# A change to a kernel

A Trainium2 kernel in raw Bass. Each change is traced through the code before it is run; then its result is given, and at the end why.

## The inputs

From the reference program:

~~~python
kernel_name = 'mk_gps_d2_gnn_r8_df8da5'
~~~

The reference program's inputs, by name, type and shape:

~~~text
x: float32 [1250, 512]
src: int32 [20000]
dst: int32 [20000]
L0_gnn_Wl0: float32 [512, 512]
L0_gnn_bl0: float32 [512]
L0_gnn_Wr0: float32 [512, 512]
L0_gnn_Wl1: float32 [512, 512]
L0_gnn_bl1: float32 [512]
L0_gnn_Wr1: float32 [512, 512]
L0_mix_w_qkv: float32 [1536, 512]
L0_mix_w_proj: float32 [512, 512]
L0_mix_b_proj: float32 [512]
L0_mix_w_q: float32 [8, 64]
L0_mix_w_k: float32 [8, 64]
L0_ffn_Wr: float32 [512, 8]
L0_ffn_br: float32 [8]
L0_ffn_W1: float32 [8, 512, 256]
L0_ffn_b1: float32 [8, 256]
L0_ffn_W2: float32 [8, 256, 512]
L0_ffn_b2: float32 [8, 512]
L1_gnn_t_emb: float32 [256]
L1_gnn_W: float32 [512, 512]
L1_gnn_b: float32 [512]
L1_gnn_Wt: float32 [256, 512]
L1_gnn_bt: float32 [512]
L1_mix_Wq: float32 [512, 512]
L1_mix_bq: float32 [512]
L1_mix_Wk: float32 [512, 512]
L1_mix_bk: float32 [512]
L1_mix_Wv: float32 [512, 512]
L1_mix_bv: float32 [512]
L1_mix_Wo: float32 [512, 512]
L1_mix_bo: float32 [512]
L1_mix_gamma: float32 [512]
L1_mix_beta: float32 [512]
L1_ffn_gate_w: float32 [64, 512]
L1_ffn_gate_b: float32 [64]
L1_ffn_w1: float32 [64, 512, 256]
L1_ffn_w3: float32 [64, 512, 256]
L1_ffn_w2: float32 [64, 256, 512]
~~~

## The kernel

This version passes the check below. Parts that the changes do not touch are left out, as marked.

~~~python
from contextlib import ExitStack
import concourse.bass as bass
from concourse import mybir
F32 = mybir.dt.float32
F16 = mybir.dt.float16
BF16 = mybir.dt.bfloat16
I32 = mybir.dt.int32
U32 = mybir.dt.uint32
ALU = mybir.AluOpType
ACT = mybir.ActivationFunctionType
AX = mybir.AxisListType
N, D, EDGES = 1250, 512, 20000
NP = 125
NT = N // NP
KD = D // 128
EC = 125
CPR = 2
# ... lines 18 to 24 left out
NBASE = 64
CH = [(0, 500), (500, 500), (1000, 250)]
# ... lines 27 to 35 stand in the diff
E0, H0 = 8, 256
E1, H1N = 64, 256
GROUPS, GSIZE, TOPG = 8, 8, 4
CAP = 1024
ROUTE_SCALE = 2.5
BANKS = 8
SB = 128
WSETS = 4
BLOCKS0 = 24
BLOCKS1 = 150
# ... lines 46 to 50 left out
class Products:
    def __init__(self):
        self.at, self.order, self.count = {}, [], {"act": 0, "dve": 0}
# ... lines 54 to 57 left out
    def add(self, key, consumer):
        self.count[consumer] += 1
        self.at[key] = (len(self.order), consumer, self.count[consumer])
        self.order.append(key)
        b = self.ring[self.turnof % len(self.ring)]
        self.turnof += 1
        self.banks[key], self.previous[key] = b, self.latest.get(b)
        self.latest[b] = key
    def bank(self, key):
        return self.banks[key]
    def done(self, key):
        return self.at[key][0] + 1
    def used(self, key):
        return self.at[key][1:]
    def before(self, key):
        return self.previous[key]
# ... lines 74 to 80 stand in the diff
        self.parts = 6 if gated else 3
# ... lines 82 to 89 stand in the diff
        self.onehot_made = sem(name + "_onehot_made")
        self.index_found = sem(name + "_index_found")
# ... lines 92 to 136 left out
def plan_products():
    pr = Products()
# ... lines 139 to 148 left out
    for key in (("wmix", 0), ("wmix", 1), ("top",), ("wmix", 2), ("spread",), ("wmix", 3)):
# ... lines 150 to 162 left out
    for c, (t0, t1) in enumerate(TC):
# ... lines 164 to 173 left out
    for j in range(KD * NC):
        pr.add(("norm", *divmod(j, NC)), "dve")
        pr.add(("agg2", *divmod(j, NC)), "act")
        if j == 1:
# ... lines 178 to 195 stand in the diff
               wq, wqt, wk, wkt, wv, wprojt, bproj, wr, br, w1e, b1e, w2e, b2e, zeros_d,
               wg, bg, wt, bt, wq1, wk1, bk1, wv1, bv1, wo1, bo1, gamma, beta,
               gwt, gb, w1, w3, w2, xf0_d, y0_d, xf_d, out):
    pr = plan_products()
    with ExitStack() as ctx:
        def sb(name, shape, dt=F32):
            return ctx.enter_context(nc.sbuf_tensor(name, shape, dt))
        def sem(name):
            return ctx.enter_context(nc.semaphore(name))
        X = sb("X", [128, NT, D])
        XN = sb("XN", [128, NT, D])
        XNT = sb("XNT", [128, KD, N])
        AT = sb("AT", [128, NT * N])
        T1 = sb("T1", [128, KD * N])
        T2 = sb("T2", [128, NT * D])
        H1 = sb("H1", [128, NT * KD * 129])
        WW = sb("W", [128, 4 * KD * D])
        W = [WW[:, i * KD * D:(i + 1) * KD * D] for i in range(4)]
        SM = sb("SM", [128, 3 * D])
        ident = sb("ident", [128, 128])
# ... lines 216 to 236 left out
        w4 = [w.rearrange("p (k d) -> p k d", k=KD) for w in W]
# ... lines 238 to 253 left out
        key = xflat[0:EC, 4420:4744]
# ... lines 255 to 288 left out
        lane = cols[:, 36:40]
        C_BL0, C_WQ, C_WK, C_BQ, C_TE = 0, 1, 2, 3, 4
        product_done = sem("product_done")
        act_used = sem("act_used")
        dve_used = sem("dve_used")
# ... lines 294 to 309 left out
        dstep = sem("dstep")
        var_ready, std_ready, xn_ready = sem("var_ready"), sem("std_ready"), sem("xn_ready")
        L = {}
# ... lines 313 to 317 left out
        def brow(v, n=NP):
            return v.rearrange("(a d) -> a d", a=1).to_broadcast([n, v.shape[0]])
        def wview(v):
# ... lines 321 to 327 stand in the diff
        second_zero, merged = sem("second_zero"), sem("merged")
        rows_out, rows0_out = sem("rows_out"), sem("rows0_out")
        x_ready = sem("x_ready")
        z_ready, xb_ready, xg_ready = sem("z_ready"), sem("xb_ready"), sem("xg_ready")
        gcnb_ready = sem("gcnb_ready")
        u_ready, ug_ready, gates_in, gates_split = sem("u_ready"), sem("ug_ready"), sem("gates_in"), sem("gates_split")
# ... lines 334 to 343 stand in the diff
        iota8 = sb("iota8", [NP, 8])
        def pair_of(at, width):
# ... lines 346 to 354 stand in the diff
            t, o = at
            take_ = []
            for width in (blocks, blocks, blocks, blocks, experts, experts, experts, experts, experts, experts, 12):
                take_.append(t[:, o:o + width])
                o += width
            r0b, idxf, gates, ex, cum, nload, nblk, cuma, cumb, junk, bcols = take_
            return dict(r0b=r0b[0:NP], idxf=idxf, gates=gates, expert_of=ex[0:1].bitcast(I32),
                        cum_i=cum[0:1].bitcast(I32), nload=nload, nblk=nblk, cuma=cuma, cumb=cumb, junk=junk,
                        bcols=bcols)
        def routes_of(v, experts):
            return v.bitcast(BF16).rearrange("p (e t c) -> p e t c", e=experts, t=NT)
        def hot_of(t, at):
            return [t[0:NP, at + 640 * i:at + 640 * (i + 1)].bitcast(BF16).rearrange("p (t s) -> p t s", t=NT)
                    for i in range(2)]
        def small_of(t, at, deep):
            return dict(shifted=[t[0:NP, at + 8 * i:at + 8 * i + 5].bitcast(BF16) for i in range(2)],
                        idxs=[t[:, at + 16 + i:at + 17 + i].bitcast(U32) for i in range(2)],
                        idxt=t[:, at + 18:at + 22],
                        idxg=[t[:, at + 22 + i:at + 23 + i].bitcast(U32) for i in range(deep)])
        m0 = Moe("m0", sem, E0, BLOCKS0, False, wring=WW[:, :].rearrange("p (s f) -> p s f", s=WSETS),
                 hot=hot_of(H1, 512), routes=routes_of(H1[0:NP, 3900:4020], E0), rank=H1[0:NP, 4200:4280],
                 iota128=H1[0:NP, 4280:4344].bitcast(BF16), iota_s=H1[0:NP, 4350:4478], rows=xf0_d,
# ... lines 377 to 383 stand in the diff
        tones = T2[:, 1024:1024 + 250].rearrange("p (k n) -> p k n", k=2)
        gcnb, bkb, bvb = SM[0:NP, 0:512], SM[0:NP, 512:1024], SM[0:NP, 1024:1536]
        btmp = T2[0:NP, 1536:2048]
        kr, qc = xraw, t1c
        aggc = H1[:, 0:KD * N].rearrange("p (k n) -> p k n", k=KD)
# ... lines 389 to 394 left out
        yr = XN[0:NP]
        staged = [W[0][:, 512 * i:512 * (i + 1)] for i in range(4)]
        kvb = W[3][:, 0:512].rearrange("p (k m) -> p k m", k=KD)
        ksb = W[3][:, 512:1024].rearrange("p (k m) -> p k m", k=KD)
        same = W[3][:, 1024:1152]
# ... lines 400 to 416 stand in the diff
            eng.wait_ge(m.table_ready, 1)
            blocks = eng.value_load(m.cum_i[:, m.experts - 1:m.experts], min_val=m.experts,
# ... lines 419 to 425 stand in the diff
            sp.dma_start(rows_i[:, 0, :], src.rearrange("(r e) -> r e", r=ER)).then_inc(edges_in, 16)
            sp.dma_start(ident[:, :], ident_d).then_inc(const_in, 16)
            sp.dma_start(rowno, iota_d[0:ER, N:N + 2]).then_inc(const_in, 16)
            sp.dma_start(iota32, iota_d[0:NP, 0:WD * NT]).then_inc(iota_in, 16)
# ... lines 430 to 449 left out
            for t in range(NT):
                sp.dma_start(X[0:NP, t, :], x[t * NP:(t + 1) * NP, :]).then_inc(x_in[t], 16)
            sp.wait_ge(product_done, pr.done(("agg1", KD - 1, NC - 1)))
            sp.dma_start(bl1b, brow(bl1)).then_inc(L["bl1b"], 16)
            sp.dma_start(bprojb, brow(bproj)).then_inc(L["bprojb"], 16)
            sp.wait_ge(product_done, pr.done(("mix", NT - 1)))
# ... lines 456 to 462 stand in the diff
            def expert(m, e, s):
                if m.gated:
# ... lines 465 to 468 left out
                    last, at = w2, 2048
# ... lines 470 to 519 left out
            sp.wait_ge(product_done, pr.done(("v", NT - 1)))
            sp.dma_start(w4[2], wview(wg)).then_inc(L["wg"], 16)
            sp.dma_start(same, same_d).then_inc(L["same"], 16)
            sp.dma_start(bob, brow(bo1)).then_inc(L["bo"], 16)
            sp.wait_ge(dve_used, pr.used(("v", NT - 1))[1])
# ... lines 525 to 538 stand in the diff
            for t0, t1 in TB:
                for t in range(t0, t1):
                    sp.wait_ge(x_ready, t + 1)
                    store_rows(out, X, t)
                for t in range(t0, t1):
                    sp.wait_ge(xn_ready, 3 * NT + t + 1)
# ... lines 545 to 548 left out
        def _(pool):
# ... lines 550 to 612 left out
            for t in range(NT):
                nc.gpsimd.tensor_tensor(X[0:NP, t, :], X[0:NP, t, :], gcnb, ALU.add).then_inc(xg_ready, 1)
            pool.wait_ge(product_done, pr.done(("agg2", KD - 1, NC - 1)))
            fill_routes(m1)
            pool.wait_ge(L["gamma"], 16)
# ... lines 618 to 624 stand in the diff
                for i in range(3):
                    nc.gpsimd.tensor_copy(parts[i], gate).then_inc(gates_split, 1)
                    if i < 2:
                        pool.wait_ge(gates_split, 5 * b + 2 * i + 1)
                        nc.gpsimd.tensor_tensor(gate, gate, parts[i], ALU.subtract).then_inc(gates_split, 1)
                        pool.wait_ge(gates_split, 5 * b + 2 * i + 2)
# ... lines 631 to 644 left out
        def take(eng, key):
            eng.wait_ge(product_done, pr.done(key))
            return psum[pr.bank(key)]
        @block.scalar
        def _(act):
            root_no, centre_no = [0], [0]
            def roots(t0=0, t1=NT):
                root_no[0] += 1
                act.wait_ge(var_ready, root_no[0])
                nc.scalar.activation(nv[:, 1, t0:t1], nv[:, 0, t0:t1], ACT.Sqrt).then_inc(std_ready, 1)
            def centred():
                centre_no[0] += 1
                act.wait_ge(centre_ready, centre_no[0])
            def centre(to, rows, t, done):
                nc.scalar.activation(to[0:NP, t, :], rows[0:NP, t, :], ACT.Identity, bias=nv[:, 3, t:t + 1],
                                     scale=nv[:, 2, t:t + 1]).then_inc(done, 1)
# ... lines 661 to 700 left out
            def turned_tile(ln, t):
                p = take(act, ("turn", ln, t))
                nc.scalar.activation(XNT[:, :, t * NP:(t + 1) * NP],
                                     p[:, 0:KD * NP].rearrange("p (k n) -> p k n", k=KD), ACT.Copy
                                     ).then_inc(act_used, 1)
# ... lines 706 to 775 left out
            for k in range(KD):
                for c, (c0, cn) in enumerate(CH):
                    p = take(act, ("agg2", k, c))
                    nc.scalar.activation(aggc[:, k, c0:c0 + cn], p[:, 0:cn], ACT.Copy, scale=1 / XSCALE).then_inc(act_used, 1)
                    if 2 <= k * NC + c < 2 + KD:
# ... lines 781 to 811 stand in the diff
            step = [0]
            def link(ins):
                step[0] += 1
                ins.then_inc(dstep, 1)
                dve.wait_ge(dstep, step[0])
# ... lines 817 to 822 left out
            def stats(rows, t):
                stat_done[0] = mark(V.bn_stats(st[:, t, :], rows[:, t, :]))
# ... lines 825 to 863 left out
            def normalize(rows, to):
                for t in range(NT):
# ... lines 866 to 881 stand in the diff
                                ).then_inc(dve_used, 1)
                dve.wait_ge(dve_used, pr.used(("load" + layer,))[1])
# ... lines 884 to 886 left out
                now, then = m.cuma, m.cumb
                for i in range((m.experts - 1).bit_length()):
                    V.tensor_copy(then[:, 0:1 << i], now[:, 0:1 << i])
# ... lines 890 to 906 stand in the diff
                    between()
                dve.wait_ge(routes_filled, (NT + 2) * (1 if m is m0 else 2))
                p = take(dve, ("table" + layer,))
                V.tensor_scalar(m.r0b, p[0:NP, 0:m.blocks], 1.0, None, ALU.add)
                V.tensor_copy(m.expert_of, p[0:1, 256:256 + m.blocks]).then_inc(dve_used, 1)
                dve.wait_ge(dve_used, pr.used(("table" + layer,))[1])
# ... lines 913 to 1216 left out
            for t in range(NT):
# ... lines 1218 to 1226 left out
                dve.wait_ge(dve_used, pr.used(("mix", t))[1])
# ... lines 1228 to 1236 stand in the diff
            dve.wait_ge(dve_used, pr.used(("route0",))[1])
# ... lines 1238 to 1240 left out
            for t in range(NT):
# ... lines 1242 to 1258 stand in the diff
            block_loop(m0)
# ... lines 1260 to 1331 left out
            def mixed(t0, t1):
                for t in range(t0, t1):
                    p = take(dve, ("out", t))
                    dve.wait_ge(xb_ready, t + 1)
                    summed[t] = mark(V.tensor_tensor(yr[:, t, :], p[0:NP, :], XN[0:NP, t, :], ALU.add))
                    dve.wait_ge(dstep, summed[t])
                    dve.sem_inc(dve_used, 1)
                    if t > t0:
# ... lines 1340 to 1372 stand in the diff
                link(V.tensor_tensor(by_tile(sc), by_tile(score[:, wide]),
# ... lines 1374 to 1420 stand in the diff
                link(V.tensor_tensor(by_tile(sel_[:, wide]), by_tile(sel_[:, wide]),
                                     gs.rearrange("p (t a) -> p t a", a=1).to_broadcast([NP, n, E1]), ALU.mult))
            def keep(b):
# ... lines 1424 to 1451 stand in the diff
            mm = nc.tensor.matmul
            pe_big = [None] * NG
            def bank(key):
                before = pr.before(key)
                if before:
                    who, n = pr.used(before)
                    pe.wait_ge(used_sem[who], n)
                return psum[pr.bank(key)]
            def turn(ln, between=None):
# ... lines 1461 to 1473 left out
                def add(half, t, counts, start=False, stop=False):
                    return mm(p[:, 0:cn], half[t][:, k * 128:(k + 1) * 128], counts[:, t, c0:c0 + cn],
                              start=start, stop=stop, skip_group_check=True)
# ... lines 1477 to 1533 left out
            def tile_product(key, terms, width=D, inc=True):
                p = bank(key)
                n = len(terms) * KD
                i = 0
                t = key[-1]
                for a, w in terms:
                    for k in range(KD):
                        last = mm(p[0:NP, 0:width], a[:, k, t * NP:(t + 1) * NP], w[:, k, :], start=(i == 0),
# ... lines 1542 to 1557 stand in the diff
                p = bank(("table" + layer,))
                for at, i in ((0, 2), (256, 0)):
                    for h, width in ((0, 128), (1, m.blocks - 128)):
# ... lines 1561 to 1568 stand in the diff
                    pe.sem_inc(counter, CREDIT)
                pe.wait_ge(m.table_ready, 1)
                if not m.gated:
                    pe.wait_ge(L["b1"], 16)
# ... lines 1573 to 1767 left out
            def route(t):
# ... lines 1769 to 1772 left out
                pe.wait_ge(act_used, pr.used(("turn", 1, t))[1])
# ... lines 1774 to 1777 left out
            turn(1, lambda t: route(t - 4) if t >= 4 else None)
# ... lines 1779 to 1787 stand in the diff
                    turn_tile(2, t)
                pe.wait_ge(L["wq1"], 32)
                pe.wait_ge(act_used, pr.used(("turn", 2, t1 - 1))[1])
# ... lines 1791 to 1817 left out
            for j in range(KD * NC):
# ... lines 1819 to 1831 left out
                elif 2 <= j < 2 + KD:
                    if j == 2:
                        pe.wait_ge(dve_used, pr.used(("kvt",))[1])
                        pe.wait_ge(L["wo"], 16)
                    mm(bank(("joint", j - 2))[:, :], kvb[:, j - 2, :], w4[1][:, j - 2, :], start=True, stop=True
                       ).then_inc(product_done, 1)
# ... lines 1838 to 1874 stand in the diff
    import concourse.bacc as bacc
# ... lines 1876 to 1881 left out
    ident = np.eye(128, dtype=np.float32)
    lane = np.arange(128)
    same = (lane[:, None] // HD == lane[None, :] // HD).astype(np.float32)
    head = (np.arange(D)[:, None] // HD == np.arange(HEADS)[None, :]).astype(np.float32)
    before = (np.arange(NP)[:, None] < np.arange(NP)[None, :]).astype(np.float32)
# ... lines 1887 to 1924 left out
~~~

## The check

Each version is built for the chip and then run in the instruction-level simulator with its race detector on. The run must end, and the outputs must be finite and agree with the reference within bounds. A version can fail by a data race, a semaphore race, a deadlock, NaN or inf, wrong values, a read of memory that it has not written, or a refusal by the build. The simulator fills memory that was never written with NaN and refuses most reads of bytes that still belong to an earlier tile.

## Change 1, to the kernel above

~~~diff
--- before.py
+++ after.py
@@ -27,9 +27,8 @@
 NC = len(CH)
 CG = [(0, 350), (350, 350), (700, 350), (1050, 200)]
 NG = len(CG)
-TB = [(0, 6), (6, NT)]
+TB = [(0, 4), (4, 8), (8, NT)]
 TC = [(c0 // NP, (c0 + cn) // NP) for c0, cn in CH]
-GATE_CH = [[(0, 500), (500, 250)], [(750, 500)]]
 HEADS, HD = 8, 64
 SCALE = HD ** -0.5
 EPS = 1e-5
@@ -74,7 +73,7 @@
 class Moe:
     def __init__(self, name, sem, experts, blocks, gated, wring, hot, routes, rank, iota128, iota_s, rows, sums,
                  r0b, idxf, gates, expert_of, cum_i, nload, nblk, cuma, cumb, junk, bcols, shifted, idxg, idxs, idxt,
-                 route_now, chosen, earlier, xg, ahead, unroll, b1=None, b2=None):
+                 route_now, chosen, small16, xg, ahead, unroll, b1=None, b2=None):
         self.xg, self.ahead, self.unroll, self.deep = xg, ahead, unroll, len(xg)
         self.experts, self.blocks, self.gated = experts, blocks, gated
         self.width = 2 * H1N if gated else H0
@@ -82,8 +81,10 @@
         self.wring, self.hot, self.routes, self.rank = wring, hot, routes, rank
         self.iota128, self.iota_s, self.rows, self.sums, self.b1, self.b2 = iota128, iota_s, rows, sums, b1, b2
         self.r0b, self.idxf, self.gates, self.expert_of, self.cum_i = r0b, idxf, gates, expert_of, cum_i
+        self.bcols16 = bcols[:, 8:10].bitcast(BF16)
         self.nload, self.nblk, self.cuma, self.cumb, self.junk, self.bcols = nload, nblk, cuma, cumb, junk, bcols
-        self.chosen, self.earlier = chosen, earlier
+        self.chosen = chosen
+        self.before_m, self.before16, self.ones16, self.ident16 = small16
         self.route_now, self.shifted, self.idxg, self.idxs, self.idxt = route_now, shifted, idxg, idxs, idxt
         self.weights_arrived = sem(name + "_weights_arrived")
         self.table_ready = sem(name + "_table_ready")
@@ -178,18 +179,27 @@
             pr.add(("kvt",), "dve")
         elif 2 <= j < 2 + KD:
             pr.add(("joint", j - 2), "act")
-    for b, (t0, t1) in enumerate(TB):
+    def turned_and_gated(b):
+        for t in range(*TB[b]):
+            pr.add(("turn", 3, t), "act")
+        pr.add(("gate", b), "act")
+    for t0, t1 in TB[:2]:
         for t in range(t0, t1):
             pr.add(("out", t), "dve")
         for t in range(t0, t1):
             pr.add(("gcn", t), "dve")
-    for b, (t0, t1) in enumerate(TB):
-        for t in range(t0, t1):
-            pr.add(("turn", 3, t), "act")
-        for c in range(len(GATE_CH[b])):
-            pr.add(("gate", b, c), "act")
-        pr.add(("score", b), "act")
-    for key in (("pos", 0), ("load1",), ("pos", 1), ("table1",)):
+    turned_and_gated(0)
+    pr.add(("out", NT - 2), "dve")
+    pr.add(("score", 0), "act")
+    pr.add(("out", NT - 1), "dve")
+    turned_and_gated(1)
+    pr.add(("pos", 0), "dve")
+    pr.add(("gcn", NT - 2), "dve")
+    pr.add(("score", 1), "act")
+    pr.add(("gcn", NT - 1), "dve")
+    turned_and_gated(2)
+    pr.add(("score", 2), "act")
+    for key in (("pos", 1), ("load1",), ("pos", 2), ("table1",)):
         pr.add(key, "dve")
     return pr
 def gps_kernel(nc, x, src, dst, ident_d, same_d, head_d, before_d, iota_d, win_d, cols_d, wl0t, wr0t, wl1t, bl1, wr1t,
@@ -321,7 +331,7 @@
             return v.rearrange("(k p) o -> p k o", p=128)
         names = ["wl0", "wr0", "wl1", "wr1", "wqt", "wq", "cols", "wk", "wkt", "wv", "wproj", "bl1b", "bprojb",
                  "router", "br", "b1", "b2", "iota0", "before0", "wt", "bgb", "btb", "wg",
-                 "wq1", "wk1", "wv1", "bk", "bv", "wo", "bo", "gamma", "beta", "same", "gw", "gb", "before", "outs"]
+                 "wq1", "wk1", "wv1", "bk", "bv", "wo", "bo", "gamma", "beta", "same", "gw", "gb", "before", "iota1", "outs"]
         for n_ in names:
             load_sem(n_)
         m0_done = sem("m0_done")
@@ -334,10 +344,9 @@
         exp_ready, map_ready = sem("exp_ready"), sem("map_ready")
         soft_in, soft_out = sem("soft_in"), sem("soft_out")
         q_in, q_ready = sem("q_in"), sem("q_ready")
-        mask_ready = sem("mask_ready")
         routes_filled, norm0_ready = sem("routes_filled"), sem("norm0_ready")
         stage = sem("stage")
-        S_Z, S_MASK0, S_TABLE0, S_LAST, S_TABLE1 = 1, 2, 3, 4, 6
+        S_Z, S_MASK0, S_TABLE0, S_LAST, S_TABLE1 = 1, 2, 3, 4, 7
         routerw = SM[:, 1280:1312].rearrange("p (k e) -> p k e", k=KD)
         r0 = [H1[0:NP, i * 80:(i + 1) * 80].rearrange("p (t e) -> p t e", t=NT) for i in range(6)]
         brb = H1[0:NP, 480:488]
@@ -346,9 +355,9 @@
             return [T1[:, at + i * width:at + (i + 1) * width] for i in range(2)]
         xg, xt_, ysb = pair_of(0, D), pair_of(1024, D), pair_of(2048, D)
         sgb, hrb, htb = pair_of(3072, H1N), pair_of(3584, H1N), pair_of(4096, H1N)
-        before_m = T1[0:NP, 4620:4620 + NP]
-        before16 = T1[0:NP, 4745:4808].bitcast(BF16)[:, 0:NP]
-        ones16 = T1[0:NP, 4808:4809].bitcast(BF16)[:, 0:1]
+        def small16_of(t, at):
+            return (t[0:NP, at:at + NP], t[0:NP, at + 125:at + 188].bitcast(BF16)[:, 0:NP],
+                    t[0:NP, at + 188:at + 189].bitcast(BF16)[:, 0:1], t[:, at + 189:at + 253].bitcast(BF16))
         ones_row = ones[0:1, 0:1].to_broadcast([1, 128])
         B_H, B_X, B_TH, B_IDX, B_Y = [0, 1], [2, 3], 4, 5, [6, 7]
         def tables(at, experts, blocks):
@@ -377,7 +386,7 @@
                  sums=(y0_d, y0_d),
                  b1=H1[0:1, 1800:1800 + E0 * H0], b2=T2[:, 0:E0 * D],
                  route_now=[H1[0:NP, 4700 + 20 * i:4715 + 20 * i].bitcast(BF16) for i in range(2)],
-                 chosen=T1[0:NP, 4810:4850].bitcast(BF16), earlier=T1[0:NP, 4850:4890].bitcast(BF16),
+                 chosen=T1[0:NP, 4880:4920].bitcast(BF16), small16=small16_of(T1, 4620),
                  xg=xg, ahead=AHEAD0, unroll=UNROLL0, **tables((H1, 4500), E0, BLOCKS0), **small_of(small, 16, 2))
         wt2 = T2[:, 0:1024].rearrange("p (k o) -> p k o", k=2)
         wq_pairs = [v.rearrange("p (k o) -> p k o", k=2) for v in (T2[:, 4096:5120], SM[:, 0:1024])]
@@ -400,17 +409,18 @@
         bob = W[3][0:NP, 1152:1664]
         gammab, betab = SM[0:NP, 512:1024], SM[0:NP, 1024:1536]
         m1 = Moe("m1", sem, E1, BLOCKS1, True, wring=AT[:, 0:WSETS * 3072].rearrange("p (s f) -> p s f", s=WSETS),
-                 hot=hot_of(T2, 1920), routes=routes_of(T2[0:NP, 3200:5120], E1), rank=W[2][0:NP, 512:1152],
+                 hot=hot_of(T2, 1920), routes=routes_of(T2[0:NP, 3200:5120], E1), rank=W[1][0:NP, 0:640],
                  iota128=W[3][0:NP, 512:576].bitcast(BF16), iota_s=W[3][0:NP, 700:828], rows=xf_d,
                  sums=(out, xf0_d),
                  route_now=[W[3][0:NP, 840 + 32 * i:870 + 32 * i].bitcast(BF16) for i in range(2)],
-                 chosen=T2[0:NP, 1920:2240].bitcast(BF16), earlier=T2[0:NP, 2240:2560].bitcast(BF16),
+                 chosen=T2[0:NP, 1920:2240].bitcast(BF16), small16=small16_of(W[0], 320),
                  xg=xg + [XN[:, i, :] for i in range(2)], ahead=AHEAD1, unroll=UNROLL1,
-                 **tables((W[1], 512), E1, BLOCKS1), **small_of(W[3], 600, 4))
-        g1 = ([H1[0:NP, i * 640:(i + 1) * 640] for i in range(3)]
-              + [H1[0:NP, 1920 + 80 * i:2000 + 80 * i] for i in range(4)])
-        gate_cols = H1[0:E1, 2560:2560 + N]
-        g2 = [T2[0:NP, i * 640:(i + 1) * 640] for i in range(8)]
+                 **tables((W[1], 700), E1, BLOCKS1), **small_of(W[3], 600, 4))
+        score = T2[0:NP, 2560:3200]
+        s_, top2 = W[0][0:NP, 576:1216], W[0][0:NP, 1216:1856]
+        gs_, g8_, gm_ = (SM[0:NP, 1024 + 80 * i:1104 + 80 * i] for i in range(3))
+        gate_cols = T2[0:E1, 0:500]
+        kept_, sel_ = T2[0:NP, 640:1280], T2[0:NP, 1280:1920]
         gwv = W[0][:, 0:256].rearrange("p (k e) -> p k e", k=KD)
         gbb = W[0][0:NP, 256:320]
         def group_count(eng, m):
@@ -419,7 +429,7 @@
                                     max_val=m.blocks - m.ahead - m.unroll)
             return eng.snap((blocks + (m.unroll - 1)) // m.unroll)
         def sel_cols(t0, t1):
-            return g2[2].rearrange("p (t e) -> p e t", t=NT)[:, :, t0:t1]
+            return sel_.rearrange("p (t e) -> p e t", t=NT)[:, :, t0:t1]
         @block.sync
         def _(sp):
             sp.dma_start(rows_i[:, 1, :], dst.rearrange("(r e) -> r e", r=ER)).then_inc(edges_in, 16)
@@ -456,7 +466,7 @@
             sp.wait_ge(dve_used, pr.used(("mix", NT - 1))[1])
             sp.dma_start(brb, brow(br)).then_inc(L["br"], 16)
             b1row, b2row = (v.rearrange("(a e) m -> a (e m)", a=1) for v in (b1e, b2e))
-            sp.dma_start(before_m, before_d).then_inc(L["before0"], 16)
+            sp.dma_start(m0.before_m, before_d).then_inc(L["before0"], 16)
             sp.dma_start(m0.b1, b1row).then_inc(L["b1"], 16)
             sp.dma_start(m0.b2, b2row.to_broadcast([128, E0 * D])).then_inc(L["b2"], 16)
             sp.dma_start(m0.iota_s, iota_d[0:NP, 0:SB]).then_inc(L["iota0"], 16)
@@ -525,14 +535,13 @@
             sp.dma_start(gammab, brow(gamma)).then_inc(L["gamma"], 16)
             sp.dma_start(betab, brow(beta)).then_inc(L["beta"], 16)
             sp.wait_ge(scaled_ready, KD * NC)
+            sp.dma_start(m1.before_m, before_d).then_inc(L["before"], 16)
             sp.dma_start(gwv, wview(gwt)).then_inc(L["gw"], 16)
             sp.dma_start(gbb, brow(gb)).then_inc(L["gb"], 16)
-            sp.dma_start(m1.iota_s, iota_d[0:NP, 0:SB]).then_inc(L["before"], 16)
+            sp.dma_start(m1.iota_s, iota_d[0:NP, 0:SB]).then_inc(L["iota1"], 16)
             sp.wait_ge(product_done, pr.done(("agg2", KD - 1, NC - 1)))
             for s_ in range(WSETS):
                 expert(m1, slice(s_, s_ + 1), s_)
-            sp.wait_ge(product_done, pr.done(("out", NT - 1)))
-            sp.dma_start(before_m, before_d).then_inc(L["before"], 16)
             def store_rows(to, rows, t):
                 for r0_, rn in ((0, 112), (112, NP - 112)):
                     sp.dma_start(to[t * NP + r0_:t * NP + r0_ + rn, :], rows[r0_:r0_ + rn, t, :]).then_inc(rows_out, 16)
@@ -618,7 +627,7 @@
             for t in range(NT):
                 pool.wait_ge(u_ready, t + 1)
                 nc.gpsimd.tensor_tensor(XN[0:NP, t, :], XN[0:NP, t, :], gammab, ALU.mult).then_inc(ug_ready, 1)
-            for b, (t0, t1) in enumerate(TB):
+            for b, (t0, t1) in enumerate(TB[:2]):
                 pool.wait_ge(gates_in, b + 1)
                 gate = sel_cols(t0, t1)
                 parts = [m1.routes[:, :, t0:t1, i] for i in range(3, 6)]
@@ -781,31 +790,38 @@
                         o = k * NC + c - 2
                         p = take(act, ("joint", o))
                         nc.scalar.activation(w4[1][:, o, :], p[:, :], ACT.Copy).then_inc(act_used, 1)
+            def mean_free(to, rows, b, done):
+                roots(*TB[b])
+                centred()
+                for t in range(*TB[b]):
+                    centre(to, rows, t, done)
+            def turned_part(b):
+                for t in range(*TB[b]):
+                    turned_tile(3, t)
             def gates(b):
+                p = take(act, ("gate", b))
+                cn = (TB[b][1] - TB[b][0]) * NP
+                nc.scalar.activation(gate_cols[:, 0:cn], p[0:E1, 0:cn], ACT.Sigmoid).then_inc(act_used, 1)
+            def scores(b):
                 t0, t1 = TB[b]
-                for t in range(t0, t1):
-                    p = take(act, ("turn", 3, t))
-                    nc.scalar.activation(XNT[:, :, t * NP:(t + 1) * NP],
-                                         p[:, 0:KD * NP].rearrange("p (k n) -> p k n", k=KD), ACT.Copy
-                                         ).then_inc(act_used, 1)
-                for c, (c0, cn) in enumerate(GATE_CH[b]):
-                    p = take(act, ("gate", b, c))
-                    nc.scalar.activation(gate_cols[:, c0:c0 + cn], p[0:E1, 0:cn], ACT.Sigmoid).then_inc(act_used, 1)
                 p = take(act, ("score", b))
-                nc.scalar.activation(g1[0][:, E1 * t0:E1 * t1], p[0:NP, 0:E1 * (t1 - t0)], ACT.Copy
+                nc.scalar.activation(score[:, E1 * t0:E1 * t1], p[0:NP, 0:E1 * (t1 - t0)], ACT.Copy
                                      ).then_inc(act_used, 1)
-            for b, (t0, t1) in enumerate(TB):
-                roots(t0, t1)
-                centred()
-                for t in range(t0, t1):
-                    centre(XN, yr, t, u_ready)
-                if b:
-                    gates(b - 1)
-                roots(t0, t1)
-                centred()
-                for t in range(t0, t1):
-                    centre(XN, X, t, xn_ready)
-            gates(len(TB) - 1)
+            mean_free(XN, yr, 0, u_ready)
+            mean_free(XN, X, 0, xn_ready)
+            mean_free(XN, yr, 1, u_ready)
+            turned_part(0)
+            mean_free(XN, X, 1, xn_ready)
+            gates(0)
+            scores(0)
+            turned_part(1)
+            gates(1)
+            mean_free(XN, yr, 2, u_ready)
+            scores(1)
+            mean_free(XN, X, 2, xn_ready)
+            turned_part(2)
+            gates(2)
+            scores(2)
             block_loop(m1)
         @block.vector
         def _(dve):
@@ -866,16 +882,9 @@
                     V.tensor_scalar(to[0:NP, t, :], rows[:, t, :], mv[:, t, 0:1], nv[:, 2, t:t + 1],
                                     ALU.subtract, ALU.mult).then_inc(xn_ready, 1)
             def begin_sum(m):
-                V.tensor_copy(before16, before_m)
-                V.memset(ones16, 1.0)
-                link(V.memset(m.earlier[:, 0:m.experts], 0.0))
-            def add_sum(m, mask, t0, t1):
-                e = m.experts
-                link(V.tensor_copy(m.chosen[:, t0 * e:t1 * e], mask))
-                for t in range(t0 + 1, min(t1 + 1, NT)):
-                    link(V.tensor_tensor(m.earlier[:, t * e:(t + 1) * e], m.earlier[:, (t - 1) * e:t * e],
-                                         m.chosen[:, (t - 1) * e:t * e], ALU.add))
-                dve.sem_inc(stage, 1)
+                V.tensor_copy(m.before16, m.before_m)
+                V.tensor_copy(m.ident16, ident[:, :])
+                link(V.memset(m.ones16, 1.0))
             def block_table(m, layer, most, between=None):
                 p = take(dve, ("load" + layer,))
                 V.tensor_scalar(m.nload, p[:, 0:m.experts], float(most), 1.0 / SB, ALU.min, ALU.mult
@@ -890,17 +899,18 @@
                     link(V.tensor_tensor(then[:, 1 << i:], now[:, 1 << i:], now[:, 0:m.experts - (1 << i)], ALU.add))
                     now, then = then, now
                 link(V.tensor_copy(m.cum_i, now[0:1, :]))
-                for h in range(-(-m.blocks // 128)):
-                    ex, done, first, past = (m.bcols[:, 4 * h + i:4 * h + i + 1] for i in range(4))
-                    b = lane[:, h:h + 1]
-                    link(V.tensor_scalar(m.junk, now, b, 0.0, ALU.is_le, ALU.add, accum_out=ex))
-                    link(V.scalar_tensor_tensor(out=m.junk, in0=now, scalar=b, in1=m.nblk, op0=ALU.is_le,
-                                                op1=ALU.mult, accum_out=done))
-                    link(V.tensor_tensor(first, b, done, ALU.subtract))
-                    link(V.tensor_scalar(past, ex, float(m.experts), float(64 * SB), ALU.is_ge, ALU.mult))
-                    link(V.scalar_tensor_tensor(out=first, in0=first, scalar=float(SB), in1=past, op0=ALU.mult,
-                                                op1=ALU.add))
-                    link(V.tensor_scalar(ex, ex, float(m.experts - 1), None, ALU.min))
+                halves = -(-m.blocks // 128)
+                ex, done, first, past = (m.bcols[:, 2 * i:2 * i + halves] for i in range(4))
+                b = lane[:, 0:halves]
+                for h in range(halves):
+                    V.tensor_scalar(m.junk, now, b[:, h:h + 1], 0.0, ALU.is_le, ALU.add, accum_out=ex[:, h:h + 1])
+                    link(V.scalar_tensor_tensor(out=m.junk, in0=now, scalar=b[:, h:h + 1], in1=m.nblk, op0=ALU.is_le,
+                                                op1=ALU.mult, accum_out=done[:, h:h + 1]))
+                link(V.tensor_tensor(first, b, done, ALU.subtract))
+                link(V.tensor_scalar(past, ex, float(m.experts), float(64 * SB), ALU.is_ge, ALU.mult))
+                V.scalar_tensor_tensor(out=m.bcols16[:, 2:2 + halves], in0=first, scalar=float(SB), in1=past,
+                                       op0=ALU.mult, op1=ALU.add)
+                link(V.tensor_scalar(m.bcols16[:, 0:halves], ex, float(m.experts - 1), None, ALU.min))
                 dve.sem_inc(stage, 1)
                 V.tensor_copy(m.iota128, m.iota_s)
                 if between:
@@ -1228,9 +1238,11 @@
                 stats(X[0:NP], t)
             finish_norm()
             normalize(X[0:NP], XN)
+            dve.wait_ge(L["before0"], 16)
+            begin_sum(m0)
             dve.wait_ge(L["br"], 16)
             p = take(dve, ("route0",))
-            lg, l8, li, mask0 = r0[0], r0[1], r0[2], r0[3]
+            lg, l8, li = r0[0], r0[1], r0[2]
             V.tensor_tensor(lg, p[0:NP, 0:80].rearrange("p (t e) -> p t e", t=NT),
                             brb.rearrange("p (a e) -> p a e", a=1).to_broadcast([NP, NT, E0]), ALU.add
                             ).then_inc(dve_used, 1)
@@ -1242,17 +1254,16 @@
                 last = V.max_index(li[:, t, :].bitcast(U32), l8[:, t, :], lg[:, t, :])
             link(last)
             link(V.tensor_copy(l8, li.bitcast(U32)))
-            V.tensor_tensor(mask0, iota8[:, :].rearrange("p (a e) -> p a e", a=1).to_broadcast([NP, NT, E0]),
-                            l8[:, :, 0:1].to_broadcast([NP, NT, E0]), ALU.is_equal).then_inc(mask_ready, 1)
-            dve.wait_ge(mask_ready, 1)
-            dve.wait_ge(L["before0"], 16)
-            begin_sum(m0)
-            add_sum(m0, mask0.rearrange("p t e -> p (t e)"), 0, NT)
+            link(V.tensor_tensor(m0.chosen.rearrange("p (t e) -> p t e", e=E0),
+                                 iota8[:, :].rearrange("p (a e) -> p a e", a=1).to_broadcast([NP, NT, E0]),
+                                 l8[:, :, 0:1].to_broadcast([NP, NT, E0]), ALU.is_equal))
+            dve.sem_inc(stage, 1)
             p = take(dve, ("pos0",))
             V.tensor_scalar(r0[4], p[0:NP, 0:80].rearrange("p (t e) -> p t e", t=NT), 1.0, None, ALU.add
                             ).then_inc(dve_used, 1)
             dve.wait_ge(dve_used, pr.used(("pos0",))[1])
-            link(V.tensor_tensor(m0.rank.rearrange("p (e t) -> p t e", t=NT), r0[4], mask0, ALU.mult))
+            link(V.tensor_tensor(m0.rank.rearrange("p (e t) -> p t e", t=NT), r0[4],
+                                 m0.chosen.rearrange("p (t e) -> p t e", e=E0), ALU.mult))
             dve.wait_ge(L["iota0"], 16)
             block_table(m0, "0", N)
             dve.wait_ge(L["b2"], 16)
@@ -1340,33 +1351,28 @@
                         stats(yr, t - 1)
                 stats(yr, t1 - 1)
                 finish_part(t0, t1)
-            def passed(t0, t1):
+            def finished(t0, t1):
                 for t in range(t0, t1):
                     p = take(dve, ("gcn", t))
                     dve.wait_ge(xg_ready, t + 1)
                     V.scalar_tensor_tensor(out=X[0:NP, t, :], in0=p[0:NP, :], scalar=cntc[:, t:t + 1],
                                            in1=X[0:NP, t, :], op0=ALU.mult, op1=ALU.add).then_inc(dve_used, 1)
-            def joined(t0, t1):
-                for t in range(t0, t1):
+                    if t > t0:
+                        stats(X[0:NP], t - 1)
                     dve.wait_ge(ug_ready, t + 1)
                     dve.wait_ge(dve_used, pr.used(("gcn", t))[1])
                     V.tensor_tensor(X[0:NP, t, :], X[0:NP, t, :], XN[0:NP, t, :], ALU.add).then_inc(x_ready, 1)
-                    if t > t0:
-                        dve.wait_ge(x_ready, t)
-                        stats(X[0:NP], t - 1)
-                dve.wait_ge(x_ready, t1)
+                    dve.wait_ge(x_ready, t + 1)
                 stats(X[0:NP], t1 - 1)
                 finish_part(t0, t1)
-            score, s, top2, gs_, g8_, gi_, gm_ = g1
-            mask_, kept_, sel_ = g2[0], g2[1], g2[2]
             def by_tile(v, e=E1):
                 return v.rearrange("p (t e) -> p t e", e=e)
             def choose(b):
                 t0, t1 = TB[b]
                 n = t1 - t0
                 wide, narrow = slice(E1 * t0, E1 * t1), slice(8 * t0, 8 * t1)
-                gs, g8, gi, gm = (v[:, narrow] for v in (gs_, g8_, gi_, gm_))
-                sc, rep = s[:, wide], sel_[:, wide]
+                gs, g8, gm = (v[:, narrow] for v in (gs_, g8_, gm_))
+                sc, rep = s_[:, wide], sel_[:, wide]
                 if b == 0:
                     dve.wait_ge(L["gb"], 16)
                 dve.wait_ge(act_used, pr.used(("score", b))[1])
@@ -1374,47 +1380,36 @@
                                      gbb.rearrange("p (a e) -> p a e", a=1).to_broadcast([NP, n, E1]), ALU.add))
                 for i in range(n * GROUPS):
                     at = E1 * t0 + 8 * i
-                    last = V.max(top2[:, at:at + 8], s[:, at:at + 8])
+                    last = V.max(top2[:, at:at + 8], s_[:, at:at + 8])
                 link(last)
                 t3 = top2[:, wide].rearrange("p (i j) -> p i j", j=8)
                 link(V.tensor_tensor(gs.rearrange("p (i j) -> p i j", j=1), t3[:, :, 0:1], t3[:, :, 1:2], ALU.add))
                 for t in range(n):
                     last = V.max(g8[:, 8 * t:8 * t + 8], gs[:, 8 * t:8 * t + 8])
                 link(last)
+                link(V.memset(by_tile(g8, 8)[:, :, TOPG:], 3e38))
                 for t in range(n):
-                    last = V.max_index(gi[:, 8 * t:8 * t + 8].bitcast(U32), g8[:, 8 * t:8 * t + 8],
-                                       gs[:, 8 * t:8 * t + 8])
+                    last = V.match_replace(gm[:, 8 * t:8 * t + 8], g8[:, 8 * t:8 * t + 8], gs[:, 8 * t:8 * t + 8], -3e38)
                 link(last)
-                link(V.tensor_copy(g8, gi.bitcast(U32)))
-                i8 = iota8[:, :].rearrange("p (a e) -> p a e", a=1).to_broadcast([NP, n, 8])
-                gmv, gsv, g8v = by_tile(gm, 8), by_tile(gs, 8), by_tile(g8, 8)
-                link(V.tensor_tensor(gmv, i8, g8v[:, :, 0:1].to_broadcast([NP, n, 8]), ALU.is_equal))
-                for j in range(1, TOPG):
-                    link(V.tensor_tensor(gsv, i8, g8v[:, :, j:j + 1].to_broadcast([NP, n, 8]), ALU.is_equal))
-                    link(V.tensor_tensor(gmv, gmv, gsv, ALU.add))
-                link(V.tensor_scalar(gm, gm, 1e30, -1e30, ALU.mult, ALU.add))
+                link(V.tensor_scalar(gm, gm, -2e38, -1e30, ALU.is_gt, ALU.mult))
                 s3 = sc.rearrange("p (i j) -> p i j", j=8)
                 link(V.tensor_tensor(s3, s3, gm.rearrange("p (i j) -> p i j", j=1).to_broadcast([NP, 8 * n, 8]),
                                      ALU.add))
                 for t in range(t0, t1):
-                    last = V.max(g8_[:, 8 * t:8 * t + 8], s[:, E1 * t:E1 * t + E1])
+                    last = V.max(g8_[:, 8 * t:8 * t + 8], s_[:, E1 * t:E1 * t + E1])
                 link(last)
                 for t in range(t0, t1):
                     last = V.match_replace(sel_[:, E1 * t:E1 * t + E1], g8_[:, 8 * t:8 * t + 8],
-                                           s[:, E1 * t:E1 * t + E1], -3e38)
+                                           s_[:, E1 * t:E1 * t + E1], -3e38)
                 link(last)
-                V.tensor_scalar(mask_[:, wide], rep, -2e38, None, ALU.is_le).then_inc(mask_ready, 1)
-                dve.wait_ge(mask_ready, 2 + b)
-                if b == 0:
-                    dve.wait_ge(L["before"], 32)
-                    begin_sum(m1)
-                add_sum(m1, mask_[:, wide], t0, t1)
+                link(V.tensor_scalar(m1.chosen[:, wide], rep, -2e38, None, ALU.is_le))
+                dve.sem_inc(stage, 1)
             def weigh(b):
                 t0, t1 = TB[b]
                 n = t1 - t0
                 wide = slice(E1 * t0, E1 * t1)
                 gs = gs_[:, t0:t1]
-                link(V.tensor_tensor(sel_[:, wide], score[:, wide], mask_[:, wide], ALU.mult))
+                link(V.tensor_tensor(sel_[:, wide], score[:, wide], m1.chosen[:, wide], ALU.mult))
                 link(V.tensor_reduce(gs, by_tile(sel_[:, wide]), AX.X, ALU.add))
                 link(V.reciprocal(gs, gs))
                 link(V.tensor_scalar(gs, gs, ROUTE_SCALE, None, ALU.mult))
@@ -1424,28 +1419,44 @@
                 t0, t1 = TB[b]
                 wide = slice(E1 * t0, E1 * t1)
                 p = take(dve, ("pos", b))[0:NP, 0:E1 * (t1 - t0)]
-                link(V.scalar_tensor_tensor(out=kept_[:, wide], in0=p, scalar=float(CAP), in1=mask_[:, wide],
+                link(V.scalar_tensor_tensor(out=kept_[:, wide], in0=p, scalar=float(CAP), in1=m1.chosen[:, wide],
                                             op0=ALU.is_lt, op1=ALU.mult))
-                V.tensor_tensor(sel_[:, wide], sel_[:, wide], kept_[:, wide], ALU.mult).then_inc(gates_in, 1)
+                link(V.tensor_tensor(sel_[:, wide], sel_[:, wide], kept_[:, wide], ALU.mult))
+                dve.sem_inc(gates_in, 1)
                 V.scalar_tensor_tensor(out=m1.rank.rearrange("p (e t) -> p t e", t=NT)[:, t0:t1, :], in0=by_tile(p),
                                        scalar=1.0, in1=by_tile(kept_[:, wide]), op0=ALU.add, op1=ALU.mult
                                        ).then_inc(dve_used, 1)
+            def split(b):
+                gate = sel_cols(*TB[b])
+                parts = [m1.routes[:, :, TB[b][0]:TB[b][1], i] for i in range(3, 6)]
+                for i in range(3):
+                    link(V.tensor_copy(parts[i], gate))
+                    if i < 2:
+                        link(V.tensor_tensor(gate, gate, parts[i], ALU.subtract))
+            dve.wait_ge(L["before"], 16)
+            begin_sum(m1)
             mixed(*TB[0])
-            passed(*TB[0])
-            joined(*TB[0])
+            finished(*TB[0])
             mixed(*TB[1])
-            passed(*TB[1])
-            joined(*TB[1])
+            finished(*TB[1])
             choose(0)
+            mixed(*TB[2])
             weigh(0)
             keep(0)
+            finished(*TB[2])
             choose(1)
+            weigh(1)
+            keep(1)
+            choose(2)
+            dve.wait_ge(L["iota1"], 16)
             def last_part():
-                weigh(1)
-                keep(1)
+                weigh(2)
+                keep(2)
+                dve.wait_ge(routes_filled, (NT + 2) * 2)
+                split(2)
             block_table(m1, "1", CAP, last_part)
-            dve.wait_ge(dve_used, pr.used(("pos", 1))[1])
-            dve.wait_ge(gates_split, 5 * len(TB))
+            dve.wait_ge(dve_used, pr.used(("pos", 2))[1])
+            dve.wait_ge(gates_split, 5 * 2)
             block_loop(m1)
         @block.tensor
         def _(pe):
@@ -1542,16 +1553,29 @@
                                   stop=(i == n - 1))
                         i += 1
                 last.then_inc(product_done, 1)
-            def ranks(m, key, at, width):
-                p = bank(key)[0:NP, 0:width]
-                mm(p, before16, m.chosen[:, at:at + width], start=True, stop=False)
-                mm(p, ones16.to_broadcast([NP, NP]), m.earlier[:, at:at + width], start=False, stop=True
-                   ).then_inc(product_done, 1)
-            def load_and_table(m, layer, between=None):
+            def earlier_tiles(p, m, width, t0, t1, tiles, start):
+                for t in tiles:
+                    at = max(t + 1, t0)
+                    mm(p[:, (at - t0) * m.experts:(t1 - t0) * m.experts], m.ones16.to_broadcast([NP, width]),
+                       m.chosen[:, t * m.experts:(t + 1) * m.experts].rearrange("p (a e) -> p a e", a=1)
+                       .to_broadcast([NP, t1 - at, m.experts]), start=start and t == tiles[0], stop=False,
+                       skip_group_check=True)
+            def ranks(m, key, t0, t1, there):
+                p = bank(key)[0:NP, 0:(t1 - t0) * m.experts]
+                earlier_tiles(p, m, NP, t0, t1, range(t0), True)
+                if there:
+                    pe.wait_ge(stage, there)
+                earlier_tiles(p, m, NP, t0, t1, range(t0, t1 - 1), t0 == 0)
+                mm(p, m.before16, m.chosen[:, t0 * m.experts:t1 * m.experts], start=False, stop=True,
+                   skip_group_check=True).then_inc(product_done, 1)
+            def load_and_table(m, layer, there, between=None):
                 p = bank(("load" + layer,))[:, 0:m.experts]
-                mm(p, ones16.to_broadcast([NP, 128]), m.chosen[:, (NT - 1) * m.experts:], start=True, stop=False)
-                mm(p, ones16.to_broadcast([NP, 128]), m.earlier[:, (NT - 1) * m.experts:], start=False, stop=True
-                   ).then_inc(product_done, 1)
+                for t in range(NT):
+                    if t == (TB[2][0] if m is m1 else 0):
+                        pe.wait_ge(stage, there)
+                    last = mm(p, m.ones16.to_broadcast([NP, 128]), m.chosen[:, t * m.experts:(t + 1) * m.experts],
+                              start=(t == 0), stop=(t == NT - 1))
+                last.then_inc(product_done, 1)
                 if between:
                     between()
                 pe.wait_ge(stage, S_TABLE0 if m is m0 else S_TABLE1)
@@ -1561,8 +1585,8 @@
                         if width > 0:
                             width = min(width, m.blocks)
                             last = mm(p[0:NP, at + 128 * h:at + 128 * h + width],
-                                      m.bcols[:, 4 * h + i:4 * h + i + 1].to_broadcast([128, NP]),
-                                      ident[:, 0:width], start=True, stop=True)
+                                      m.bcols16[:, i + h:i + h + 1].to_broadcast([128, NP]),
+                                      m.ident16[:, 0:width], start=True, stop=True)
                 last.then_inc(product_done, 1)
             def block_loop(m):
                 for counter in (m.index_found, m.x_turned, m.h_done, m.h_turned, m.y_done):
@@ -1779,9 +1803,8 @@
             for t in range(NT - 4, NT):
                 last = route(t)
             last.then_inc(product_done, 1)
-            pe.wait_ge(stage, S_MASK0)
-            ranks(m0, ("pos0",), 0, NT * E0)
-            load_and_table(m0, "0")
+            ranks(m0, ("pos0",), 0, NT, S_MASK0)
+            load_and_table(m0, "0", S_MASK0)
             block_loop(m0)
             for c, (t0, t1) in enumerate(TC):
                 for t in range(t0, t1):
@@ -1838,37 +1861,48 @@
             pe.wait_ge(scaled_ready, KD * NC)
             pe.wait_ge(act_used, pr.used(("agg2", KD - 1, NC - 1))[1])
             pe.wait_ge(L["wg"], 16)
-            for t0, t1 in TB:
-                for t in range(t0, t1):
-                    tile_product(("out", t), [(qc, w4[1])])
-                for t in range(t0, t1):
-                    tile_product(("gcn", t), [(aggc, w4[2])])
             def gate(b):
                 t0, t1 = TB[b]
                 for t in range(t0, t1):
                     turn_tile(3, t)
-                pe.wait_ge(L["gw"], 16)
-                for c, (c0, cn) in enumerate(GATE_CH[b]):
-                    p = bank(("gate", b, c))
-                    pe.wait_ge(act_used, pr.used(("turn", 3, min(t1, -(-(c0 + cn) // NP)) - 1))[1])
-                    for k in range(KD):
-                        last = mm(p[0:E1, 0:cn], gwv[:, k, :], XNT[:, k, c0:c0 + cn], start=(k == 0),
-                                  stop=(k == KD - 1))
-                    last.then_inc(product_done, 1)
+                if b == 0:
+                    pe.wait_ge(L["gw"], 16)
+                p = bank(("gate", b))
+                pe.wait_ge(act_used, pr.used(("turn", 3, t1 - 1))[1])
+                for k in range(KD):
+                    last = mm(p[0:E1, 0:(t1 - t0) * NP], gwv[:, k, :], XNT[:, k, t0 * NP:t1 * NP], start=(k == 0),
+                              stop=(k == KD - 1))
+                last.then_inc(product_done, 1)
+            def turn_scores(b):
+                t0, t1 = TB[b]
                 p = bank(("score", b))
-                pe.wait_ge(act_used, pr.used(("gate", b, len(GATE_CH[b]) - 1))[1])
+                pe.wait_ge(act_used, pr.used(("gate", b))[1])
+                for t in range(t1 - t0):
+                    last = nc.tensor.transpose(p[0:NP, E1 * t:E1 * (t + 1)], gate_cols[:, t * NP:(t + 1) * NP],
+                                               ident[0:E1, 0:E1])
+                last.then_inc(product_done, 1)
+            def out_tile(t):
+                tile_product(("out", t), [(qc, w4[1])])
+            def gcn_tile(t):
+                tile_product(("gcn", t), [(aggc, w4[2])])
+            for t0, t1 in TB[:2]:
                 for t in range(t0, t1):
-                    last = nc.tensor.transpose(p[0:NP, E1 * (t - t0):E1 * (t - t0 + 1)],
-                                               gate_cols[:, t * NP:(t + 1) * NP], ident[0:E1, 0:E1])
-                last.then_inc(product_done, 1)
+                    out_tile(t)
+                for t in range(t0, t1):
+                    gcn_tile(t)
             gate(0)
+            out_tile(NT - 2)
+            turn_scores(0)
+            out_tile(NT - 1)
             gate(1)
-            t0, t1 = TB[0]
-            pe.wait_ge(stage, S_LAST)
-            ranks(m1, ("pos", 0), E1 * t0, E1 * (t1 - t0))
-            pe.wait_ge(stage, S_LAST + 1)
-            t0, t1 = TB[1]
-            load_and_table(m1, "1", lambda: ranks(m1, ("pos", 1), E1 * t0, E1 * (t1 - t0)))
+            ranks(m1, ("pos", 0), *TB[0], S_LAST)
+            gcn_tile(NT - 2)
+            turn_scores(1)
+            gcn_tile(NT - 1)
+            gate(2)
+            turn_scores(2)
+            ranks(m1, ("pos", 1), *TB[1], S_LAST + 1)
+            load_and_table(m1, "1", S_LAST + 2, lambda: ranks(m1, ("pos", 2), *TB[2], None))
             block_loop(m1)
 def kernel(x, src, dst, **w):
     import numpy as np
~~~

### Trace

**Step 1, inventory.**
- Constants: `TB` becomes (0,4), (4,8), (8,10); `GATE_CH` goes.
- `Moe`: `earlier` goes; `small16` and `bcols16` come.
- Plan: new order of out, gcn, turn, gate, score, pos, load, table over the PSUM ring.
- Semaphores: `mask_ready` goes, `iota1` comes, `S_TABLE1` is 7.
- Buffers: small16 in T1 4620 (m0) and W[0] 320 (m1); m1 rank in W[1] 0:640, tables at W[1] 700; score, gate_cols, kept_, sel_ in T2; s_, top2 in W[0]; gs_, g8_, gm_ in SM 1024:1264.
- SP: `before` is loaded earlier, `iota1` apart. Pool: splits two parts only.
- ACT: new order. DVE: `finished`, `choose`, `split`, bf16 table columns.
- PE: `earlier_tiles`, `ranks`, `load_and_table`, new tail.

**Step 2, ranges.** W[0] has 2048 columns. gwv 0:256, gbb 256:320, before_m 320:445, before16 445:508, ones16 508:509, ident16 509:573, s_ 576:1216, top2 1216:1856: disjoint. For m0 in T1 (5000 columns): htb ends at 4608, before_m 4620:4745, before16 4745:4808, ones16 4808, ident16 4809:4873, chosen 4880:4920: disjoint. m1 tables take 4·150 + 6·64 + 12 = 996, so 700:1696 in W[1], clear of rank. `bcols` is 12 wide: four pairs fill 0:8, `bcols[:, 8:10]` gives four bf16. T2: gate_cols 0:500, kept_ 640:1280, sel_ 1280:1920, chosen 1920:2240, score 2560:3200, routes from 3200. Hot overlaps chosen and score; the DVE reads both for the last time in `last_part`, ahead of its `block_loop(m1)`.

**Step 3, are moved buffers still in use?** W[1] is w4[1] for `out`. `keep(0)` is the first to write rank, after `mixed(*TB[2])` has taken ("out", 9), so no out matmul is left. gcn 8 and 9 read W[2] and aggc in H1; nothing in the new tail writes either, since g1 has left H1. W[0] is also `staged`. The before DMA waits `scaled_ready`, like gwv, and `begin_sum(m1)` waits `L["before"]`. SM 1024:1264 lies on betab. Its reader is in omitted lines; `gcnb` is added to X by Pool and DVE has waited `xg_ready` for 8 tiles before `choose(0)`. The printed lines do not show the beta read, so a small doubt stays.

**Step 4, does DVE read ident before it has arrived?** `begin_sum(m0)` waits `before0`. SP issued that DMA after product_done of mix, which needs PE transposes with ident. The order is transitive.

**Step 5, stage values.** Z 1, mask0 2, table0 3, choose(0) 4, choose(1) 5, choose(2) 6, table1 7. PE waits 2, 2, 3, then 4, 5, 6, 7. The load matmuls of tiles 0..7 run before the wait for 6, but pos 1 has already waited for 5. Closed by `if t == (TB[2][0] if m is m1 else 0)`.

**Step 6, orders.** Plan tail: out0-3, gcn0-3, out4-7, gcn4-7, turn0-3, gate0, out8, score0, out9, turn4-7, gate1, pos0, gcn8, score1, gcn9, turn8-9, gate2, score2, pos1, load1, pos2, table1. PE issues exactly this. ACT takes turn, gate, score per part, as planned. DVE takes out8, out9, pos0, gcn8, gcn9, pos1, load1, pos2, table1. All agree.

**Step 7, can it deadlock?** Assume a ring of eight, since `BANKS = 8`; its set-up is omitted. turn0..3 follow out4..7, gate0 follows gcn4, out8 gcn5, score0 gcn6, out9 gcn7. ACT holds in `turned_part(0)` while DVE is in `finished(1)`. PE needs out7 used, which `mixed(1)` gave, and pool has u_ready from `mean_free(XN, yr, 1)`, issued before. Next `mixed(2)` needs ACT's fifth roots, behind gates(1): that needs turn4-7, whose xn_ready came from ACT already. pos0 follows out8, used in `mixed(2)`; score1 follows out9. gcn9 follows turn4. ACT's scores(1) precedes roots six; score1 lies behind pos0 (stage 4 given) and gcn8 (bank of score0). table1 follows gcn9. No cycle. var_ready order u0, x0, u1, x1, u2, x2 is the same on both engines.

**Step 8, the shared gate_cols.** ACT's gates(1) overwrites columns that PE transposes for score 0. ACT took score 0 in `scores(0)` first. The same holds for part 2.

**Step 9, rank sums.** For (0,4): t=0 writes columns 64:256 with start, t=1 128:256, t=2 192:256, then before16 over 0:256 without start. The Trainium skill's PSUM page says first_mm clears bits over the whole bank, so columns 0:64 are overwritten and the rest accumulate. Part (4,8): t=0 starts on the whole 0:256. Part (8,10): tiles 0..7 whole, tile 8 on 64:128. m0: t=0 writes 8:80, t=8 72:80. The values are right. For m1 the moving operand is [125, n, 64] against a flat output; element counts agree and the step of 0 stays in the free dimensions. The shape check of the builder is not printed.

**Step 10, bf16 table columns.** Expert index at most 63. The offset is a multiple of 128: at most 64+149 = 213 times 128, exact in 8 significant bits. `bcols16[:, i + h]` reads 2, 3 and 0, 1, the slots written. The ident16 partner is bf16 too.

**Step 11, unlinked pair.** `V.tensor_scalar(m.junk, ..., accum_out=ex...)` is followed by a `scalar_tensor_tensor` writing m.junk with no wait. The second reads now, b, nblk: no read after write. It is a write after write on one strict FIFO queue, and junk is never read. ex is read only after the link. The Trainium skill's VectorE page warns of read-after-write, which this pair is not. Whether the detector objects is not shown.

**Step 12, group mask.** g8 places 4..7 are set to 3e38, which matches nothing; the four top sums become -3e38; `is_gt -2e38` times -1e30 gives 0 for chosen groups and -1e30 otherwise. Each step is linked.

**Step 13, gate split.** Pool makes 5 increments for each of two parts; DVE waits 10 at the end. `split(2)` waits routes_filled and touches tiles 8, 9 only, while pool touches 0..7: interleaved yet distinct bytes. sel_ for part 2 is linked before use. `gates_in` reaches 3, pool waits 1 and 2.

**Step 14, finished().** stats(X, t-1) runs after the x_ready wait of the previous trip. nv of the part is rewritten only after ug_ready of all its tiles, hence after ACT read it.

**Step 15, weighing.** No fault is found. The riskiest new access is rank on W[1], closed by `mixed(*TB[2])` ahead of `keep(0)`. Remaining doubts are the junk pair, the broadcast moving operand and the unseen beta reader. The forecast is a pass.

Verdict before the run: it passes the check (chance of passing: 77 in 100).

### Result

The version failed with a data race.

~~~text
RaceCondition: Single-core race (core 0)
WRITE(H1) without proper synchronization with prior op WRITE(H1) which is DVE instruction #762, but this WRITE is only synchronized with DVE instructions through #761.
Prior Instruction I-4810 : DVE TensorScalarPtr wait:S[dstep]>=126 out=[dt.float32@H1_set+4636:[[5160, 128], [1, 8]], dt.float32@H1_set+4644:[[5160, 128], [1, 1]]] in=[dt.float32@H1_set+4628:[[5160, 128], [1, 8]], dt.float32@cols_set+36:[[40, 128], [1, 1]], 0] op0=AluOpType.is_le reverse0=False op1=AluOpType.add reverse1=False apply_transpose=False is_tensor_scalar_addr=False is_scalar_tensor_tensor=False is_tensor_tensor_scan=False negate_second_output=False 
Current Instruction I-4811 : DVE TensorScalarPtr out=[dt.float32@H1_set+4636:[[5160, 128], [1, 8]], dt.float32@H1_set+4646:[[5160, 128], [1, 1]]] in=[dt.float32@H1_set+4628:[[5160, 128], [1, 8]], dt.float32@cols_set+36:[[40, 128], [1, 1]], dt.float32@H1_set+4612:[[5160, 128], [1, 8]]] op0=AluOpType.is_le reverse0=False op1=AluOpType.mult reverse1=False apply_transpose=False is_tensor_scalar_addr=False is_scalar_tensor_tensor=True is_tensor_tensor_scan=False negate_second_output=False  update:S[dstep]++1
~~~

## Trying a fix

Step 11 named this pair and wrongly let it go: I-4810 and I-4811 both write `m.junk`, H1 columns 4636 to 4643, and I-4811 is synchronized only through DVE #761, not #762. The repair restores the first write's completion wait. Other printed unlinked neighbours write separate bytes.

~~~diff
--- before.py
+++ after.py
@@ -904,5 +904,5 @@
                 b = lane[:, 0:halves]
                 for h in range(halves):
-                    V.tensor_scalar(m.junk, now, b[:, h:h + 1], 0.0, ALU.is_le, ALU.add, accum_out=ex[:, h:h + 1])
+                    link(V.tensor_scalar(m.junk, now, b[:, h:h + 1], 0.0, ALU.is_le, ALU.add, accum_out=ex[:, h:h + 1]))
                     link(V.scalar_tensor_tensor(out=m.junk, in0=now, scalar=b[:, h:h + 1], in1=m.nblk, op0=ALU.is_le,
                                                 op1=ALU.mult, accum_out=done[:, h:h + 1]))
~~~

`link` makes the first write complete before the second one starts, in both tables and both halves. It keeps its own count in `step[0]`, so later `dstep` waits move with it, and no buffer or stage value changes. The race stopped the run in the first table, so the whole second layer is still untried: the broadcast moving operand there, the left-out reader of `betab` and the new bank order could hide a second fault. A pass is still the likelier end. Chance of passing: 77 in 100.

The patched version passed the check.

The pass bears out the missing wait on the first `m.junk` write, and no second fault showed; the patched version was not run on a chip. The patch cures the race by ordering the two writes. It restores one removed wait per pass of the `halves` loop (one pass in the first table, two in the second) and keeps the rest of the change. A separate scratch output for one of the two instructions would be another place to mend.

## Why change 1 failed

The rule that decides the case comes from the detector's message: two writes to the same bytes by Vector instructions need synchronization, although both run on one engine. Before the change, a `link` around each of the two instructions supplied it. The `accum_out` columns were never in conflict.

On a chip harm is unlikely. The Trainium skill's PSUM page gives VectorE a strict FIFO queue, its VectorE page warns of stale same-engine reads, and no printed line reads junk, so either order leaves the same results. Only the checker objects.

The trace in hindsight. Step 11 reached the exact pair and dismissed it: "It is a write after write on one strict FIFO queue, and junk is never read." That argues about useful values on the chip, while the check runs a race detector and lists a data race as failure. The step then added "Whether the detector objects is not shown", and step 15 ranked the pair as a mere doubt.

The printed code pointed the other way: the passing kernel waited after both junk writes, and the diff removes the first wait. Unlinked neighbours such as `V.tensor_copy(then[:, 0:1 << i], ...)` before the linked add, or the two `bcols16` writes, have disjoint outputs.

Step 10's 213 covers only table columns in use; lanes past block 149 may give larger offsets, but no identity column selects them. The broadcast moving operand and the `betab` region, both doubted in step 15, raised no objection in the patched version.

To carry over. When a change removes a completion wait between two Vector instructions, compare their output ranges, throwaway outputs beside `accum_out` included. This race detector treats an unsynchronized overwrite of one Vector instruction's output by another as a race even if nothing reads the bytes.
